# A change to a kernel

A Trainium2 kernel in raw Bass. Each change is traced through the code before it is run; then its result is given, and at the end why.

## The inputs

From the reference program:

~~~python
kernel_name = 'mk_adaln_ffn_d2_seqx_r8_70a462'
~~~

The reference program's inputs, by name, type and shape:

~~~text
x: float32 [128, 32, 256]
itok_B_1_198: int32 [128]
itok_Bx257_0_4111: int32 [128, 257]
itok_B_37_3939: int32 [128]
L0_cond_weights: float32 [200, 32, 32]
L0_ffn_gate_weight: float32 [8, 256]
L0_ffn_gate_lora_A: float32 [16, 256]
L0_ffn_gate_lora_B: float32 [8, 16]
L0_ffn_gate_up_proj: float32 [8, 256, 256]
L0_ffn_down_proj: float32 [8, 128, 256]
L0_ffn_gup_lora_A: float32 [8, 16, 256]
L0_ffn_gup_lora_B: float32 [8, 256, 16]
L0_ffn_down_lora_A: float32 [8, 16, 128]
L0_ffn_down_lora_B: float32 [8, 256, 16]
L1_cond_Wq: float32 [256, 256]
L1_cond_Wk: float32 [128, 256]
L1_cond_Wv: float32 [128, 256]
L1_cond_Wo: float32 [256, 256]
L1_cond_q_norm_scale: float32 [32]
L1_cond_k_norm_scale: float32 [32]
L1_cond_k_blocks: float32 [4112, 4, 16, 32]
L1_cond_v_blocks: float32 [4112, 4, 16, 32]
L1_ffn_w_router: float32 [2, 256]
L1_ffn_w_fc: float32 [2, 1024, 256]
L1_ffn_w_proj: float32 [2, 256, 1024]
~~~

## The kernel

This version passes the check below. Parts that the changes do not touch are left out, as marked.

~~~python
from contextlib import ExitStack
import numpy as np
import concourse.bass as bass
from concourse import mybir
from concourse.alu_op_type import AluOpType as ALU
F32 = mybir.dt.float32
I32 = mybir.dt.int32
ACT = mybir.ActivationFunctionType
AX = mybir.AxisListType
P = 128
B, T, D = 128, 32, 256
NT = B * T // P
BT = P // T
NX = 5
E0, I0, R0 = 8, 128, 16
E1, H1 = 2, 1024
N0 = (2 * B * T + E0 * (P - 1)) // P + 1
N1 = (B * T + E1 * (P - 1)) // P
H, G, HD = 8, 4, 32
KW = G * HD
BLK, NBLK, NPHYS = 16, 257, 4112
WIN = 128
NR = 11
NE = 3
QR = 4
KR = (WIN + T + QR - 1) // QR + 1
NK = QR * KR
OFF = WIN + QR - 2
KP = 64 + KR
RING = 8
KV_LAG = 10
NG = B // 8
NH = H + G
RW = D + 2
QK = NH * HD
SCALE = 256.0 ** -0.5
EPS = 1e-6
BIG = 65536.0
TWO_PI = 2 * np.pi
# ... lines 40 to 42 left out
def constants():
    at, cols, n = {}, [], 0
    p = np.arange(P)
    def put(name, a):
        nonlocal n
        a = np.broadcast_to(np.asarray(a, np.float32), (P, np.shape(a)[-1]))
        at[name] = (n, n + a.shape[1])
        cols.append(a)
        n += a.shape[1]
# ... lines 52 to 64 left out
    put("quad", np.tile(np.arange(QR), NR)[None, :])
# ... lines 66 to 73 left out
    def __init__(self, eng, sem):
        self.eng, self.sem, self.base, self.n = eng, sem, 0, 0
    def mark(self, ins):
        self.n += 1
        ins.then_inc(self.sem, 1)
    def join(self):
        self.eng.wait_ge(self.sem, self.base + self.n)
    def link(self, ins):
        self.mark(ins)
        self.join()
    def enter(self, k, per_round):
        self.start = self.base + self.n
        self.base, self.n, self.per_round = self.start + k * per_round, 0, per_round
    def leave(self, rounds):
        assert self.n == self.per_round, (self.n, self.per_round)
        self.base, self.n = self.start + rounds * self.per_round, 0
class Step:
    def __init__(self, s, r, q, n, unroll, full):
        self.s, self.r, self.q, self.n, self.unroll, self.full = s, r, q, n, unroll, full
    def has(self, off):
        return self.full or 0 <= self.s + off < self.n
    def slot(self, off=0):
        return (self.q + off) % self.unroll
    def turn(self, off=0):
        return self.r + (self.q + off) // self.unroll
def skewed(eng, n, unroll, lead, lag, chain=None, per_round=0):
    rounds = (n - lead - lag) // unroll
    for s in range(-lead, lag):
        yield Step(s, s // unroll, s % unroll, n, unroll, False)
    with eng.Fori(0, rounds) as k:
        if chain:
            chain.enter(k, per_round)
        for u in range(lag, lag + unroll):
            yield Step(k * unroll + u, k + u // unroll, u % unroll, n, unroll, True)
        if chain:
            chain.leave(rounds)
    for s in range(lag + rounds * unroll, n + lag):
        yield Step(s, s // unroll, s % unroll, n, unroll, False)
def unrolled(n, unroll, lead, lag):
    for s in range(-lead, n + lag):
        yield Step(s, s // unroll, s % unroll, n, unroll, False)
def wait(eng, sem, value):
    if isinstance(value, int):
        if value <= 0:
            return
    else:
        assert value.min_val >= 1, value.min_val
    eng.wait_ge(sem, value)
def col(ap, i, n=1):
    return ap[:, bass.ds(i, n)]
def build(nc, at, x, kv_lens, table, cond, consts, cond_w, gate_t, gate_a, gate_bt, gup, down, gup_a, gup_bt,
          down_a, down_bt, wqkv, wo, norm_scale, cache, router1, fc, proj, out):
    with ExitStack() as ctx:
        def sb(name, shape, dt=F32):
            return ctx.enter_context(nc.sbuf_tensor(name, shape, dt))
        def dram(name, shape, dt=F32):
            return nc.dram_tensor(name, shape, dt, kind="Internal").ap()
        def sem(name):
            return ctx.enter_context(nc.semaphore(name))
        def sems(name, n):
            return [sem(f"{name}{i}") for i in range(n)]
        bank = [ctx.enter_context(nc.psum_tensor(f"bank{i}", [P, 512], F32)) for i in range(8)]
# ... lines 136 to 142 left out
        rows = sb("rows", [P, NT * RW])
# ... lines 144 to 147 left out
        work = sb("work", [P, 10240])
        wqkv_sb = sb("wqkv_sb", [P, 2 * 512])
# ... lines 150 to 163 left out
        guard = sb("guard", [P, 2])
# ... lines 165 to 176 left out
        def c(name):
            a, b = at[name]
            return cst[:, a:b]
        ident = c("ident")
# ... lines 181 to 240 left out
        kv = [kvring[:, k * 1024:k * 1024 + 1024] for k in range(RING)]
        sc = [work[:, 8192 + k * 2 * NK:8192 + (k + 1) * 2 * NK] for k in range(2)]
        pr = [work[:, 8848 + k * 2 * NK:8848 + (k + 1) * 2 * NK] for k in range(2)]
        mn, sm, ri = ([work[:, 9504 + k * 8 + j * 4:9506 + k * 8 + j * 4] for j in range(2)] for k in range(3))
        pn = [work[:, k * 1024:k * 1024 + 1024] for k in range(4)]
        pen = [work[:, 4096 + k * 168:4096 + k * 168 + NK] for k in range(4)]
        kt = [work[:, 4800 + k * 2 * NK:4800 + (k + 1) * 2 * NK] for k in range(2)]
        pt = [wqkv_sb[0:KP, k * 512:k * 512 + 512] for k in range(2)]
        ot = [route[:, 1280 + k * 256:1536 + k * 256] for k in range(2)]
        qb = [cosine[:, k * 256:k * 256 + 256] for k in range(2)]
        junk = [sine[:, k * 256:k * 256 + 256] for k in range(2)]
        wdiff = wr1[:, 0:D]
        kbank, sbank, tbank, vbank = bank[0], [bank[1:3], bank[3:5]], bank[5], bank[6:8]
        s4_in = sems("kv_rows_in", RING)
        s4_qb = sems("att_q_in", 2)
        s4_pen = sems("att_penalty_in", 4)
        s4_rr = sem("att_ranks_read")
# ... lines 258 to 295 left out
        onehot0, onehot1 = route[:, 1024:1280], route[:, 1024:1024 + 2 * E1]
        def stage3_drained(eng):
            eng.wait_ge(s3_tq, NT)
            for k in range(4):
                eng.wait_ge(s3_st[k], 16 * NT // 4)
                eng.wait_ge(s3_sc[k], 16 * NT // 4)
        @block.sync
        def _(sp):
# ... lines 304 to 317 left out
            def store_y(g):
                sp.wait_ge(s1_yc, BT * g + BT)
                sp.dma_start(y_dram.rearrange("(i p) d -> p i d", p=P)[:, BT * g:BT * g + BT, :],
                             rows[:, BT * g * RW:(BT * g + BT) * RW].rearrange("p (i d) -> p i d", d=RW)[:, :, 0:D]).then_inc(s_yst, 16)
# ... lines 322 to 326 left out
            for g in range(NT // BT - 2, NT // BT):
                store_y(g)
            sp.dma_start(wqkv_sb[:], wqkv).then_inc(s_w, 16)
            sp.dma_start(wo_sb[:], wo).then_inc(s_w, 16)
            sp.dma_start(nscale[:], norm_scale).then_inc(s_w, 16)
# ... lines 332 to 351 left out
            for b in range(B):
                if b % BT == 0:
                    tile = b // BT
                    wait(sp, s4_s, BT * (tile - 1))
                    sp.dma_start(qb[tile % 2], qt[:, tile * 256:tile * 256 + 256]).then_inc(s4_qb[tile % 2], 16)
                offset = nc.s_assert_within(sp.value_load(offset_i[0:1, b:b + 1]), 0, OFF,
                                            skip_runtime_bounds_check_because="offsets lie in the table")
                wait(sp, s4_ttr, 2 * (b - 3))
                sp.dma_start(pen[b % 4], c("window")[:, bass.ds(offset, NK)]).then_inc(s4_pen[b % 4], 16)
            def fc_weights(tile):
                expert = nc.s_assert_within(sp.value_load(te1[0:1, tile:tile + 1]), 0, E1 - 1,
                                            skip_runtime_bounds_check_because="tile experts are clamped")
                wait(sp, s6_f, 2 * tile - 2)
                sp.dma_start(fc_s[tile % 2], fc[:, bass.ds(expert * 2048, 2048)]).then_inc(s6_fc[tile % 2], 16)
# ... lines 366 to 379 left out
        def _(pool):
            def gather(dst, src, index, done, bound=None):
                kw = {} if bound is None else {"bounds_check": bound, "oob_is_err": False}
                pool.indirect_dma_start(dst, None, src, bass.IndirectOffsetOnAxis(ap=index, axis=0), **kw).then_inc(done, 16)
            def scatter(dst, src, index, done, bound=None):
                kw = {} if bound is None else {"bounds_check": bound, "oob_is_err": False}
                pool.indirect_dma_start(dst, bass.IndirectOffsetOnAxis(ap=index, axis=0), src, None, **kw).then_inc(done, 16)
            pool.wait_ge(s_cond, 16)
            gather(cw_buffer, cond_w.rearrange("s c d -> s (c d)"), cond_i[:, 0:1], s_cwg)
            def stage_blocks(k):
                gather(block_buffer, cache_blocks, entry_i[:, k:k + 1], s_stg)
            def copy_blocks(k):
                pool.wait_ge(s_stg, 16 * (k + 1))
                pool.dma_start(copies_blocks[k], block_buffer).then_inc(s_stw, 16)
# ... lines 394 to 419 left out
            def cached(i):
                wait(pool, s4_pv, 2 * (i - RING + 1))
                gather(kv[i % RING], cache_quads, read_i[:, i:i + 1], s4_in[i % RING], NPHYS * BLK // QR - 1)
            def written(i):
                pool.wait_ge(s4_in[i % RING], 32 * (i // RING) + 16)
                gather(kv[i % RING], copies_quads, read_i[:, B // 2 + i:B // 2 + i + 1], s4_in[i % RING], NE * B * BLK // QR - 1)
            for k in range(4):
# ... lines 427 to 444 left out
            pool.wait_ge(s_zw1, 16)
            def scatter_tile(i):
                pool.wait_ge(s_slot, i // 2 + 2)
                pool.wait_ge(s4_wc, i + 1)
                scatter(slots1, rows[:, i * RW:i * RW + RW], slot_i[:, 2 * NT + i:2 * NT + i + 1], s_sc1)
            stage3_drained(pool)
# ... lines 451 to 453 left out
            for s in range(B + 20):
                i = s // 2 - 3 + RING
                if s % 2 == 0 and RING <= i < B // 2:
                    cached(i)
                if s % 2 == 1 and RING <= i - 1 < B // 2:
                    wait(pool, s4_pv, min(s - 4, B))
                    written(i - 1)
                if s % 8 in (6, 0) and s >= 22:
                    wait(pool, s4_tp, min(s - 2, B))
                    scatter_tile(2 * ((s - 22) // 8) + (s % 8 == 0))
# ... lines 464 to 466 left out
            for i in range(-2, N1):
                m = i + 2
                if m < N1:
                    pool.wait_ge(s6_in[m % 4], 16 * (m // 4) + 16)
                    wait(pool, s6_e, m - 3)
                    wait(pool, s6_st[m % 2], 16 * (m // 2 - 1))
                    pool.tensor_copy(meta[m % 4].bitcast(I32), ys[m % 4][:, D:RW].bitcast(I32)).then_inc(s6_m, 1)
                if 0 <= i + 1 < N1:
                    pool.wait_ge(s6_m, i + 2)
# ... lines 476 to 481 left out
        def _(act):
            ch = Chain(act, s_ac)
            for st in unrolled(NT, 4, 2, 1):
                if st.has(2):
                    tile = st.s + 2
                    act.wait_ge(s1_y, tile + 1)
                    act.activation(col(rows, tile * RW, D), bank[tile % 2][:, 0:D], ACT.Copy).then_inc(s1_yc, 1)
                if st.has(0):
                    act.wait_ge(s1_yt, st.s + 1)
# ... lines 491 to 513 left out
            for st in skewed(act, N0, 4, 3, 5):
# ... lines 515 to 519 left out
                if st.has(-3):
                    q = st.slot(-3) % 2
                    act.wait_ge(s2_ta, st.s - 2)
                    wait(act, s2_d, st.s - 4)
                    act.activation(hat[q], bank[4 + q][:, 0:P], ACT.Copy).then_inc(s2_tac, 1)
            act.wait_ge(s_ang, 1)
            act.activation(sine[:], sine[:], ACT.Sin).then_inc(s_rope, 1)
            act.activation(cosine[:], cosine[:], ACT.Sin).then_inc(s_rope, 1)
            for st in skewed(act, NT, 4, 2, 6):
                if st.has(1):
                    q = st.slot(1) % 2
                    act.wait_ge(s3_t, st.s + 2)
                    wait(act, s3_q, st.s)
                    act.activation(x1t[q], bank[q][:, 0:D], ACT.Copy).then_inc(s3_tc, 1)
                if st.has(-1):
                    q = st.slot(-1)
# ... lines 536 to 538 left out
                if st.has(-5):
                    act.wait_ge(s3_tq, st.s - 4)
                    act.activation(col(qt, (st.s - 5) * 2 * P, 2 * P).rearrange("p (b h t) -> p h b t", b=BT, h=2),
                                   bank[4 + st.slot(-5) % 2][:, 0:2 * P].rearrange("p (h b t) -> p h b t", h=2, b=BT),
                                   ACT.Copy, scale=-SCALE).then_inc(s3_tqc, 1)
                if st.has(-2):
                    q = st.slot(-2)
                    act.wait_ge(s3_q, st.s - 1)
                    wait(act, s3_sc[q], 16 * st.turn(-2))
                    act.activation(qkv[q][:, QK:512], pbank[q][:, QK:512], ACT.Copy).then_inc(s3_v, 1)
                    act.wait_ge(s3_ms, st.s - 1)
                    wait(act, s3_xn, st.s - 3)
                    act.activation(sd[q % 2], ms[q % 2], ACT.Sqrt, bias=c("eps"), scale=1.0 / HD).then_inc(s3_sd, 1)
            stage3_drained(act)
            for st in skewed(act, B, 8, 5, 12):
                if st.has(-3):
                    q = st.slot(-3) % 2
                    act.wait_ge(s4_tp, st.s - 2)
                    wait(act, s4_pv, st.s - 4)
                    act.activation(pt[q], tbank[0:KP, :], ACT.Copy).then_inc(s4_tpc, 1)
                if st.q % 4 == 3 and st.has(-7):
                    tile, t = 2 * st.turn(-7) + st.slot(-7) // 4, st.slot(-7) // 4
                    act.wait_ge(s4_pv, BT * (tile + 1))
                    act.activation(ot[t], vbank[t][:, 0:D], ACT.Copy).then_inc(s4_oc, 1)
                if st.q % 4 == 1 and st.has(-9):
                    tile, t = 2 * st.turn(-9) + st.slot(-9) // 4, st.slot(-9) // 4
                    act.wait_ge(s4_w, tile + 1)
                    act.activation(col(rows, tile * RW, D), vbank[t][:, D:2 * D], ACT.Copy).then_inc(s4_wc, 1)
                if st.has(2):
                    q = st.slot(2) % 2
                    act.wait_ge(s4_ttr, 2 * (st.s + 3))
                    wait(act, s4_pn, st.s + 1)
                    for g in range(2):
                        act.activation(pr[q][:, g * NK:g * NK + NK], sc[q][:, g * NK:g * NK + NK], ACT.Exp,
                                       bias=mn[q][:, g:g + 1], scale=-1.0, accum_out=sm[q][:, g:g + 1]).then_inc(s4_ex, 1)
            for st in skewed(act, 2 * N1, 8, 3, 2):
                if st.q % 2 == 1 and st.has(3):
                    tile, tile_slot, t = 4 * st.turn(3) + st.slot(3) // 2, st.slot(3) // 2, st.slot(3) // 2 % 2
                    act.wait_ge(s6_t, tile + 1)
                    wait(act, s6_f, 2 * tile - 2)
                    act.activation(yst[t], bank[7 * t][:, 0:D], ACT.Copy).then_inc(s6_tc, 1)
                    act.wait_ge(s6_m, tile + 1)
                    wait(act, s6_w, tile - 1)
                    act.activation(ew[t], meta[tile_slot][:, 1:2], ACT.Exp).then_inc(s6_e, 1)
                if st.has(2):
                    h = st.s + 2
                    act.wait_ge(s6_f, h + 1)
                    wait(act, s6_l, h - 1)
                    act.activation(half[st.slot(2) % 2], bank[1 + st.slot(2) % 2][:, :], ACT.Copy, scale=0.5).then_inc(s6_h, 1)
                    act.wait_ge(s6_l, h + 1)
                    wait(act, s6_p, h - 1)
                    act.activation(av[st.slot(2) % 2], lk[st.slot(2) % 2], ACT.Square).then_inc(s6_a, 1)
        @block.tensor
        def _(pe):
# ... lines 593 to 598 left out
            pe.wait_ge(s_diag, 1)
            pe.matmul(bank[6][:, :], c("ones"), diag, start=True, stop=True).then_inc(s_er, 1)
            pe.wait_ge(s1_bd, 16 * BT)
            pe.wait_ge(s_gatec, 1)
# ... lines 603 to 631 left out
            def fold(e):
                wait(pe, s_foldc, 2 * (e - 1))
                for h in range(2):
                    pe.matmul(bank[e % 2][:, h * 256:h * 256 + 256], lora_gup_a[:, e * D + h * P:e * D + h * P + P],
                              lora_gup_b[:, e * 256:e * 256 + 256], start=True, stop=True)
                pe.matmul(bank[2 + e % 2][:, 0:D], lora_down_a[:, e * I0:e * I0 + I0],
                          lora_down_b[:, e * D:e * D + D], start=True, stop=True).then_inc(s_fold, 1)
# ... lines 639 to 664 left out
            def turn_indices():
                pe.wait_ge(s_turn, 1)
                pe.wait_ge(s2_tac, N0)
                pe.transpose(bank[4][:, P:2 * P], dest_b, ident)
                for w in range(2):
                    pe.matmul(bank[4][:, 2 * P + w * B // 2:2 * P + (w + 1) * B // 2], in_pair[w], c("couple"), start=True, stop=True)
                pe.matmul(bank[4][:, 3 * P:4 * P], c("ones"), offset_diag, start=True, stop=True).then_inc(s_turned, 1)
                pe.wait_ge(s_idx, 1)
            pe.wait_ge(s_te0, 1)
            pe.wait_ge(s_folded, 2 * E0)
            def expert_of(te, tile, n):
                v = pe.value_load(te[0:1, bass.ds(tile, 1)])
                return nc.s_assert_within(v, 0, n - 1, skip_runtime_bounds_check_because="tile experts are clamped")
# ... lines 678 to 735 left out
            def group_ranks(g):
                pe.wait_ge(s_oh, g + 2)
                pe.matmul(kbank[:, 448:448 + 2 * E1], c("before"), onehot1, start=True, stop=False)
                pe.matmul(kbank[:, 448 + E1:448 + 2 * E1], c("ones"), onehot1[:, 0:E1], start=False, stop=True)
                for i in range(2):
                    mm = pe.matmul(kbank[:, 464:464 + E1], c("ones"), onehot1[:, i * E1:i * E1 + E1],
                                   start=(i == 0), stop=(i == 1))
                mm.then_inc(s_rank, 1)
            for st in skewed(pe, B, 16, 4, 19):
                if st.q % 2 == 0 and st.has(4):
                    q, pair = st.slot(4), 8 * st.turn(4) + st.slot(4) // 2
                    pe.wait_ge(s4_in[q // 2], 32 * st.turn(4) + 32)
                    wait(pe, s4_ktc, pair)
                    if st.q % 8 == 4 and st.has(-20):
                        pe.wait_ge(s4_rr, 2 * st.turn(-20) + st.slot(-20) // 8 + 1)
                    if st.q % 8 == 2 and st.has(-18):
                        group_ranks(2 * st.turn(-18) + st.slot(-18) // 8)
                    for r in range(QR):
                        mm = pe.transpose(kbank[:, r * KP:r * KP + KP], kv[q // 2][0:KP, r * 256:r * 256 + KW], ident[0:KP, 0:KP])
                    mm.then_inc(s4_kt, 1)
                elif st.q % 8 == 2 and st.has(-18):
                    pe.wait_ge(s4_ktc, B // 2)
                    pe.wait_ge(s4_rr, (st.s - 18) // 8)
                    group_ranks((st.s - 18) // 8)
                if st.has(3):
                    q, set_ = st.slot(3), st.slot(3) % 2
                    t, tile, pair = q // 4 % 2, 4 * st.turn(3) + q // 4, 8 * st.turn(3) + q // 2
                    pe.wait_ge(s4_ktc, pair + 1)
                    if q % 4 == 0:
                        pe.wait_ge(s4_qb[t], 16 * (2 * st.turn(3) + q // 8) + 16)
                    wait(pe, s4_ttr, 2 * (st.s + 2))
                    for g in range(G):
                        p0 = HD * g
                        mm = pe.matmul(sbank[set_][g // 2][64 * (g % 2):64 * (g % 2) + 64, 0:NK],
                                       qb[t][p0:p0 + HD, q % 4 * 64:q % 4 * 64 + 64],
                                       kt[q // 2 % 2][p0:p0 + HD, (q % 2) * NK:(q % 2) * NK + NK], start=True, stop=True)
                    mm.then_inc(s4_s, 1)
                if st.q % 4 == 0 and st.has(-8):
                    tile, t = 4 * st.turn(-8) + st.slot(-8) // 4, st.slot(-8) // 4 % 2
# ... lines 775 to 779 left out
                if st.has(-2):
                    q, couple = st.slot(-2), st.slot(-2) // 2 % 4
                    pe.wait_ge(s4_pn, st.s - q % 2)
                    wait(pe, s4_tpc, st.s - 2)
                    if st.has(-3):
                        wait(pe, s4_pv, st.s - 3)
                    if st.has(-3) and st.slot(-3) % 4 == 0:
                        wait(pe, s4_wc, 4 * st.turn(-3) + st.slot(-3) // 4 - 1)
                    for r in range(QR):
                        mm = pe.transpose(tbank[0:KP, r * P:r * P + P],
                                          pn[couple][:, (q % 2) * 512 + r * P:(q % 2) * 512 + r * P + KP], ident)
                    mm.then_inc(s4_tp, 1)
                if st.has(-3):
                    q, t, tile = st.slot(-3), st.slot(-3) // 4 % 2, 4 * st.turn(-3) + st.slot(-3) // 4
                    if not st.has(-2):
                        pe.wait_ge(s4_tpc, st.s - 2)
                        pe.wait_ge(s4_pv, st.s - 3)
                    for r in range(QR):
                        for g in range(2):
                            for j in range(2):
                                p0, k0 = HD * (2 * ((q + j) % 2) + g), 64 * j
                                mm = pe.matmul(vbank[t][p0:p0 + HD, 0:D].rearrange("p (h b t) -> p b h t", h=2, b=BT)[:, q % 4 - q % 2 + j, :, :],
                                               kv[q // 2][k0:k0 + KR, r * 256 + KW + p0:r * 256 + KW + p0 + HD],
                                               pt[q % 2][k0:k0 + KR, r * P + 64 * g:r * P + 64 * g + 64], start=(r == 0), stop=(r == QR - 1))
                    mm.then_inc(s4_pv, 1)
            pe.wait_ge(s_exp1, 16)
            pe.wait_ge(s_slot, NG + 2)
# ... lines 807 to 838 left out
        def _(dve):
# ... lines 840 to 874 left out
            def logit_rows(g):
                dve.wait_ge(s1_lt, g + 1)
                wait(dve, s1_lg, g - 1)
                dve.tensor_copy(lt[g % 2], bank[4][0:E0, :]).then_inc(s1_ltc, 1)
            def logits(g):
                dve.wait_ge(s1_lg, g + 1)
                dve.tensor_copy(logit0[:, g * BT * E0:(g + 1) * BT * E0], bank[5][:, 0:BT * E0]).then_inc(s1_lgc, 1)
            def by_expert(ap, n):
                return ap.rearrange("p (i e) -> p i e", e=n)
            buf = [route[:, 256 * k:256 * k + 256] for k in range(9)]
            b_eq, b_first, b_rest, b_second, _, b_incl, b_slot, b_prod, b_small = buf
            def best(logits, onehot, top, a, b):
                n = b - a
                by = lambda ap: by_expert(ap[:, a * E0:b * E0], E0)
                rev = c("rev8")[:, None, :].broadcast_to([P, n, E0])
                spread_top = lambda ap: ap[:, a:b, None].broadcast_to([P, n, E0])
                link(dve.tensor_reduce(top[:, a:b], by(logits), AX.X, ALU.max))
                link(dve.tensor_tensor(by(b_eq), by(logits), spread_top(top), ALU.is_equal))
                link(dve.tensor_tensor(by(b_eq), by(b_eq), rev, ALU.mult))
                link(dve.tensor_reduce(b_small[:, 96 + a:96 + b], by(b_eq), AX.X, ALU.max))
                link(dve.tensor_tensor(by(onehot), rev, spread_top(b_small[:, 96:128]), ALU.is_equal))
            def top_two(a, b):
                dve.wait_ge(s1_lgc, b // BT)
                part = lambda ap: ap[:, a * E0:b * E0]
                best(logit0[:], b_first, b_small[:, 0:32], a, b)
                link(dve.scalar_tensor_tensor(out=part(b_rest), in0=part(b_first), scalar=-1e30, in1=part(logit0[:]),
                                              op0=ALU.mult, op1=ALU.add))
                best(b_rest, b_second, b_small[:, 32:64], a, b)
                return dve.tensor_tensor(part(onehot0), part(b_first), part(b_second), ALU.add)
# ... lines 904 to 906 left out
            def match_blocks(a, b):
                for k in range(a, b):
                    ins = dve.scalar_tensor_tensor(out=match[:, k * NE * B:(k + 1) * NE * B], in0=entry_rows,
                                                   scalar=blocks[:, k:k + 1], in1=c("entry"), op0=ALU.is_equal, op1=ALU.mult)
                link(ins)
            def owners(a, b):
                link(dve.tensor_reduce(owner[:, a:b], match[:, a * NE * B:b * NE * B].rearrange("p (k e) -> p k e", k=b - a),
                                       AX.X, ALU.max))
# ... lines 915 to 959 left out
                ins = dve.tensor_tensor_scan(incl[:, :, e], c("ones")[:, 0:NT], total[:, :, e], 0.0, ALU.mult, ALU.add)
# ... lines 961 to 965 left out
            link(dve.tensor_tensor_scan(end, c("ones")[:, 0:E0], nt, 0.0, ALU.mult, ALU.add))
# ... lines 967 to 1011 left out
            def wrapped(a, part):
                if part in (0, 2):
                    bound, step, op = (float(np.pi), -TWO_PI, ALU.is_gt) if part == 0 else (float(-np.pi), TWO_PI, ALU.is_lt)
                    return dve.tensor_scalar(turns, a[:], bound, step, op, ALU.mult)
                if part in (1, 3):
                    return dve.tensor_tensor(a[:], a[:], turns, ALU.add)
                return dve.tensor_scalar(a[:], a[:], 3.1415925, -3.1415925, ALU.min, ALU.max)
# ... lines 1019 to 1123 left out
            for st in skewed(dve, NT, 4, 3, 7, ch, 16):
# ... lines 1125 to 1147 left out
                if st.has(3):
                    wait(dve, s3_t, st.s)
                    wait(dve, s3_st[qc], 16 * st.turn(3))
                    dve.scalar_tensor_tensor(out=x1s[qc], in0=og[qc][1], scalar=col(weight, tile + NT), in1=x1a,
                                             op0=ALU.mult, op1=ALU.add).then_inc(s3_c, 1)
                if st.has(-3):
# ... lines 1154 to 1160 left out
                    wait(dve, s3_tq, st.s - 6)
                    wait(dve, s3_sc[q4], 16 * st.turn(-3))
                    lo, hi = (lambda ap: ap.rearrange("p (h w f) -> p h w f", h=NH, w=2)[:, :, 0, :],
                              lambda ap: ap.rearrange("p (h w f) -> p h w f", h=NH, w=2)[:, :, 1, :])
# ... lines 1165 to 1173 left out
            for st in skewed(dve, B, 8, 4, 19, ch, 6):
                if st.has(1):
                    q = st.slot(1) % 2
                    dve.wait_ge(s4_ex, 2 * (st.s + 2))
                    dve.reciprocal(ri[q], sm[q]).then_inc(s4_ri, 1)
                if st.q % 2 == 0 and st.has(4):
                    pair, k = 4 * st.turn(4) + st.slot(4) // 2, st.slot(4) // 2 % 2
                    dve.wait_ge(s4_kt, pair + 1)
                    wait(dve, s4_s, 2 * pair - 2)
                    for j in range(2):
                        ins = dve.tensor_copy(kt[k][:, j * NK:j * NK + NK].rearrange("p (q r) -> p r q", r=QR),
                                              kbank[:, 0:QR * KP].rearrange("p (r x) -> p r x", r=QR)[:, :, 64 * j:64 * j + KR])
                    ins.then_inc(s4_ktc, 1)
                if st.q == 2 and st.has(-18):
                    g = st.turn(-18)
                    dve.wait_ge(s_rank, g + 2)
                    ranks1 = by_expert(kbank[:, 448:448 + 2 * E1], E1)
                    link(dve.tensor_tensor(by_expert(placed, E1), ranks1, counts[:, None, :].broadcast_to([P, 2, E1]), ALU.add))
                    dve.tensor_tensor(counts, counts, kbank[:, 464:464 + E1], ALU.add).then_inc(s4_rr, 1)
# ... lines 1193 to 1196 left out
                    link(dve.tensor_tensor(where, where, at1, ALU.subtract))
                    dve.tensor_copy(col(slot_i, 2 * NT + g * 2, 2), where).then_inc(s_slot, 1)
                if st.has(1):
                    q = st.slot(1) % 2
                    dve.wait_ge(s4_ri, st.s + 2)
                    couple, x = st.slot(1) // 2 % 4, 64 * q
                    if q == 0:
                        wait(dve, s4_tp, st.s - 5)
                    for g in range(2):
                        ins = dve.tensor_scalar(
                            pn[couple][:, (g + q) % 2 * 512:(g + q) % 2 * 512 + 512].rearrange("p (r x) -> p r x", r=QR)[:, :, x:x + KR],
                            pr[q][:, g * NK:g * NK + NK].rearrange("p (q r) -> p r q", r=QR), ri[q][:, g:g + 1], None, ALU.mult)
                    ins.then_inc(s4_pn, 1)
                if st.q % 4 == 3 and st.has(-11):
                    tile = 2 * st.turn(-11) + st.slot(-11) // 4
                    dve.wait_ge(s4_wc, tile + 1)
                    ch.mark(dve.scalar_tensor_tensor(out=junk[st.slot(-11) // 4], in0=col(rows, tile * RW, D), scalar=1.0, in1=wdiff,
                                                     op0=ALU.mult, op1=ALU.mult, accum_out=col(margins, tile)))
                if st.q == 0 and st.has(-16):
                    g = st.turn(-16)
# ... lines 1217 to 1223 left out
                if st.has(3):
                    q = st.slot(3) % 2
                    wait(dve, s4_ex, 2 * (st.s + 2))
                    dve.wait_ge(s4_s, st.s + 4)
                    dve.wait_ge(s4_pen[st.slot(3) % 4], 16 * (2 * st.turn(3) + st.slot(3) // 4) + 16)
                    dve.memset(guard[:, q:q + 1], 0.0)
                    for g in range(2):
                        dve.tensor_tensor_reduce(sc[q][:, g * NK:g * NK + NK], sbank[q][g][:, 0:NK], pen[st.slot(3) % 4],
                                                 1.0, 3e38, ALU.add, ALU.min, mn[q][:, g:g + 1]).then_inc(s4_ttr, 1)
# ... lines 1233 to 1235 left out
            for st in skewed(dve, 2 * N1, 4, 3, 4, ch, 2):
# ... lines 1237 to 1241 left out
                if st.q % 2 == 0 and st.has(0):
                    t, tile = st.q // 2, 2 * st.r + st.q // 2
                    dve.wait_ge(s6_e, tile + 1)
                    link(dve.tensor_scalar(wt[t], ew[t], 1.0, None, ALU.add))
                    dve.reciprocal(wt[t], wt[t]).then_inc(s6_w, 1)
                if st.q % 2 == 1 and st.has(0):
                    t, tile = st.q // 2, 2 * st.r + st.q // 2
# ... lines 1249 to 1254 left out
def kernel(**inputs):
# ... lines 1256 to 1258 left out
    def halves(w):
        return w.reshape(-1, P, w.shape[-1]).transpose(1, 0, 2).reshape(P, -1)
    consts, at = constants()
# ... lines 1262 to 1292 left out
    args = [nc.dram_tensor(f"in_{k}", v.shape, mybir.dt.from_np(v.dtype), kind="ExternalInput").ap()
            for k, v in arrays.items()]
    out = nc.dram_tensor("out_x", (B * T, D), F32, kind="ExternalOutput").ap()
# ... lines 1296 to 1298 left out
def norm_rows(q_scale, k_scale):
    row = np.concatenate([np.tile(q_scale, H), np.tile(k_scale, G)])
    return np.broadcast_to(row[None, :], (P, QK))
~~~

## The check

Each version is built for the chip and then run in the instruction-level simulator with its race detector on. The run must end, and the outputs must be finite and agree with the reference within bounds. A version can fail by a data race, a semaphore race, a deadlock, NaN or inf, wrong values, a read of memory that it has not written, or a refusal by the build. The simulator fills memory that was never written with NaN and refuses most reads of bytes that still belong to an earlier tile. The race detector takes semaphore waits and drains, with what follows from them, as order. Queue order serves between TensorE's matmuls and transposes, except in the row-tile case below; on another engine it does not order a compute instruction's write after an earlier compute instruction's read, whatever the distance. It also counts as data races, when nothing orders them, two engines on one PSUM bank and 32-partition quadrant, reads included; two matmuls from different row tiles of one tiling mode into one bank and quadrant; and two Pool instructions in which different Q7 cores both read or both write the same 16 partitions, the cores being counted from each operand's start partition. A wait on an engine's compute instruction covers its earlier compute instructions. Most reads of SBUF or PSUM bytes last written under another tensor's name are refused, padding included.

## Change 1, to the kernel above

~~~diff
--- before.py
+++ after.py
@@ -239,18 +239,19 @@
             "normed", "roped", "q_turned", "q_turned_copied"))
         pbank = [bank[2], bank[3], bank[6], bank[7]]
         kv = [kvring[:, k * 1024:k * 1024 + 1024] for k in range(RING)]
-        sc = [work[:, 8192 + k * 2 * NK:8192 + (k + 1) * 2 * NK] for k in range(2)]
-        pr = [work[:, 8848 + k * 2 * NK:8848 + (k + 1) * 2 * NK] for k in range(2)]
-        mn, sm, ri = ([work[:, 9504 + k * 8 + j * 4:9506 + k * 8 + j * 4] for j in range(2)] for k in range(3))
+        sc = [work[:, 5456 + k * 2 * NK:5456 + (k + 1) * 2 * NK] for k in range(4)]
+        pr = [work[:, 6768 + k * 2 * NK:6768 + (k + 1) * 2 * NK] for k in range(4)]
+        mn, sm, ri = ([work[:, 8080 + k * 8 + j * 4:8084 + k * 8 + j * 4] for j in range(2)] for k in range(3))
         pn = [work[:, k * 1024:k * 1024 + 1024] for k in range(4)]
         pen = [work[:, 4096 + k * 168:4096 + k * 168 + NK] for k in range(4)]
         kt = [work[:, 4800 + k * 2 * NK:4800 + (k + 1) * 2 * NK] for k in range(2)]
-        pt = [wqkv_sb[0:KP, k * 512:k * 512 + 512] for k in range(2)]
+        pt = [work[0:KP, 8192 + k * 512:8704 + k * 512] for k in range(4)]
         ot = [route[:, 1280 + k * 256:1536 + k * 256] for k in range(2)]
         qb = [cosine[:, k * 256:k * 256 + 256] for k in range(2)]
         junk = [sine[:, k * 256:k * 256 + 256] for k in range(2)]
         wdiff = wr1[:, 0:D]
-        kbank, sbank, tbank, vbank = bank[0], [bank[1:3], bank[3:5]], bank[5], bank[6:8]
+        kbank, sbank, tbank, rbank, vbank = bank[0], bank[1:3], bank[3:5], bank[5], bank[6:8]
+        NC = B // 2
         s4_in = sems("kv_rows_in", RING)
         s4_qb = sems("att_q_in", 2)
         s4_pen = sems("att_penalty_in", 4)
@@ -352,7 +353,7 @@
             for b in range(B):
                 if b % BT == 0:
                     tile = b // BT
-                    wait(sp, s4_s, BT * (tile - 1))
+                    wait(sp, s4_s, 2 * (tile - 1))
                     sp.dma_start(qb[tile % 2], qt[:, tile * 256:tile * 256 + 256]).then_inc(s4_qb[tile % 2], 16)
                 offset = nc.s_assert_within(sp.value_load(offset_i[0:1, b:b + 1]), 0, OFF,
                                             skip_runtime_bounds_check_because="offsets lie in the table")
@@ -451,16 +452,15 @@
             pool.wait_ge(s3_tqc, NT)
             for i in range(RING):
                 written(i)
-            for s in range(B + 20):
-                i = s // 2 - 3 + RING
-                if s % 2 == 0 and RING <= i < B // 2:
-                    cached(i)
-                if s % 2 == 1 and RING <= i - 1 < B // 2:
-                    wait(pool, s4_pv, min(s - 4, B))
-                    written(i - 1)
-                if s % 8 in (6, 0) and s >= 22:
-                    wait(pool, s4_tp, min(s - 2, B))
-                    scatter_tile(2 * ((s - 22) // 8) + (s % 8 == 0))
+            for s in range(4, NC + 12):
+                if s + 4 < NC:
+                    cached(s + 4)
+                if RING <= s + 3 < NC:
+                    pool.wait_ge(s4_kt, s + 2)
+                    written(s + 3)
+                if s >= 14 and s % 4 in (2, 3):
+                    wait(pool, s4_s, min(s + 2, NC))
+                    scatter_tile(2 * ((s - 14) // 4) + s % 4 - 2)
             for k in range(4):
                 pool.wait_ge(s3_st[k], 16 * NT // 4)
             token = lambda i: meta[i % 4][:, 0:1].bitcast(I32)
@@ -550,27 +550,33 @@
                     wait(act, s3_xn, st.s - 3)
                     act.activation(sd[q % 2], ms[q % 2], ACT.Sqrt, bias=c("eps"), scale=1.0 / HD).then_inc(s3_sd, 1)
             stage3_drained(act)
-            for st in skewed(act, B, 8, 5, 12):
-                if st.has(-3):
-                    q = st.slot(-3) % 2
-                    act.wait_ge(s4_tp, st.s - 2)
-                    wait(act, s4_pv, st.s - 4)
-                    act.activation(pt[q], tbank[0:KP, :], ACT.Copy).then_inc(s4_tpc, 1)
-                if st.q % 4 == 3 and st.has(-7):
-                    tile, t = 2 * st.turn(-7) + st.slot(-7) // 4, st.slot(-7) // 4
+            def exponentials(st, q):
+                k = 2 * (st.slot() % 2) + q
+                act.wait_ge(s4_ttr, 4 * st.s + 2 * q + 2)
+                if q == 0:
+                    wait(act, s4_pn, st.s - 1)
+                for g in range(2):
+                    act.activation(pr[k][:, g * NK:g * NK + NK], sc[k][:, g * NK:g * NK + NK], ACT.Exp,
+                                   bias=mn[k // 2][:, 2 * q + g:2 * q + g + 1], scale=-1.0,
+                                   accum_out=sm[k // 2][:, 2 * q + g:2 * q + g + 1]).then_inc(s4_ex, 1)
+            for st in skewed(act, NC, 8, 1, 8):
+                if st.q % 2 == 1 and st.has(-5):
+                    tile, t = 4 * st.turn(-5) + st.slot(-5) // 2, st.slot(-5) // 2 % 2
                     act.wait_ge(s4_pv, BT * (tile + 1))
                     act.activation(ot[t], vbank[t][:, 0:D], ACT.Copy).then_inc(s4_oc, 1)
-                if st.q % 4 == 1 and st.has(-9):
-                    tile, t = 2 * st.turn(-9) + st.slot(-9) // 4, st.slot(-9) // 4
+                if st.has(0):
+                    exponentials(st, 0)
+                if st.has(-2):
+                    wait(act, s4_pv, 2 * st.s - 6)
+                    for q in range(2):
+                        act.wait_ge(s4_tp, 2 * st.s - 3 + q)
+                        act.activation(pt[2 * (st.slot(-2) % 2) + q], tbank[q][0:KP, :], ACT.Copy).then_inc(s4_tpc, 1)
+                if st.has(0):
+                    exponentials(st, 1)
+                if st.q % 2 == 0 and st.has(-6):
+                    tile, t = 4 * st.turn(-6) + st.slot(-6) // 2, st.slot(-6) // 2 % 2
                     act.wait_ge(s4_w, tile + 1)
                     act.activation(col(rows, tile * RW, D), vbank[t][:, D:2 * D], ACT.Copy).then_inc(s4_wc, 1)
-                if st.has(2):
-                    q = st.slot(2) % 2
-                    act.wait_ge(s4_ttr, 2 * (st.s + 3))
-                    wait(act, s4_pn, st.s + 1)
-                    for g in range(2):
-                        act.activation(pr[q][:, g * NK:g * NK + NK], sc[q][:, g * NK:g * NK + NK], ACT.Exp,
-                                       bias=mn[q][:, g:g + 1], scale=-1.0, accum_out=sm[q][:, g:g + 1]).then_inc(s4_ex, 1)
             for st in skewed(act, 2 * N1, 8, 3, 2):
                 if st.q % 2 == 1 and st.has(3):
                     tile, tile_slot, t = 4 * st.turn(3) + st.slot(3) // 2, st.slot(3) // 2, st.slot(3) // 2 % 2
@@ -735,73 +741,73 @@
             pe.wait_ge(s3_tqc, NT)
             def group_ranks(g):
                 pe.wait_ge(s_oh, g + 2)
-                pe.matmul(kbank[:, 448:448 + 2 * E1], c("before"), onehot1, start=True, stop=False)
-                pe.matmul(kbank[:, 448 + E1:448 + 2 * E1], c("ones"), onehot1[:, 0:E1], start=False, stop=True)
+                wait(pe, s4_rr, g)
+                pe.matmul(rbank[:, 0:2 * E1], c("before"), onehot1, start=True, stop=False)
+                pe.matmul(rbank[:, E1:2 * E1], c("ones"), onehot1[:, 0:E1], start=False, stop=True)
                 for i in range(2):
-                    mm = pe.matmul(kbank[:, 464:464 + E1], c("ones"), onehot1[:, i * E1:i * E1 + E1],
+                    mm = pe.matmul(rbank[:, 16:16 + E1], c("ones"), onehot1[:, i * E1:i * E1 + E1],
                                    start=(i == 0), stop=(i == 1))
                 mm.then_inc(s_rank, 1)
-            for st in skewed(pe, B, 16, 4, 19):
-                if st.q % 2 == 0 and st.has(4):
-                    q, pair = st.slot(4), 8 * st.turn(4) + st.slot(4) // 2
-                    pe.wait_ge(s4_in[q // 2], 32 * st.turn(4) + 32)
-                    wait(pe, s4_ktc, pair)
-                    if st.q % 8 == 4 and st.has(-20):
-                        pe.wait_ge(s4_rr, 2 * st.turn(-20) + st.slot(-20) // 8 + 1)
-                    if st.q % 8 == 2 and st.has(-18):
-                        group_ranks(2 * st.turn(-18) + st.slot(-18) // 8)
+            for st in skewed(pe, NC, 8, 1, 13):
+                if st.has(1):
+                    q = st.slot(1)
+                    pe.wait_ge(s4_in[q], 32 * st.turn(1) + 32)
+                    wait(pe, s4_ktc, st.s + 1)
                     for r in range(QR):
-                        mm = pe.transpose(kbank[:, r * KP:r * KP + KP], kv[q // 2][0:KP, r * 256:r * 256 + KW], ident[0:KP, 0:KP])
+                        mm = pe.transpose(kbank[:, r * KP:r * KP + KP], kv[q][0:KP, r * 256:r * 256 + KW], ident[0:KP, 0:KP])
                     mm.then_inc(s4_kt, 1)
-                elif st.q % 8 == 2 and st.has(-18):
-                    pe.wait_ge(s4_ktc, B // 2)
-                    pe.wait_ge(s4_rr, (st.s - 18) // 8)
-                    group_ranks((st.s - 18) // 8)
-                if st.has(3):
-                    q, set_ = st.slot(3), st.slot(3) % 2
-                    t, tile, pair = q // 4 % 2, 4 * st.turn(3) + q // 4, 8 * st.turn(3) + q // 2
-                    pe.wait_ge(s4_ktc, pair + 1)
-                    if q % 4 == 0:
-                        pe.wait_ge(s4_qb[t], 16 * (2 * st.turn(3) + q // 8) + 16)
-                    wait(pe, s4_ttr, 2 * (st.s + 2))
-                    for g in range(G):
-                        p0 = HD * g
-                        mm = pe.matmul(sbank[set_][g // 2][64 * (g % 2):64 * (g % 2) + 64, 0:NK],
-                                       qb[t][p0:p0 + HD, q % 4 * 64:q % 4 * 64 + 64],
-                                       kt[q // 2 % 2][p0:p0 + HD, (q % 2) * NK:(q % 2) * NK + NK], start=True, stop=True)
-                    mm.then_inc(s4_s, 1)
-                if st.q % 4 == 0 and st.has(-8):
-                    tile, t = 4 * st.turn(-8) + st.slot(-8) // 4, st.slot(-8) // 4 % 2
+                if st.q % 4 == 0 and st.has(-12):
+                    group_ranks(2 * st.turn(-12) + st.slot(-12) // 4)
+                if st.q % 2 == 0 and st.has(-6):
+                    tile, t = 4 * st.turn(-6) + st.slot(-6) // 2, st.slot(-6) // 2 % 2
                     pe.wait_ge(s4_oc, tile + 1)
                     for h in range(2):
                         mm = pe.matmul(vbank[t][:, D:2 * D], ot[t][:, h * P:h * P + P], wo_sb[:, h * D:h * D + D],
                                        start=(h == 0), stop=(h == 1))
                     mm.then_inc(s4_w, 1)
                 if st.has(-2):
-                    q, couple = st.slot(-2), st.slot(-2) // 2 % 4
-                    pe.wait_ge(s4_pn, st.s - q % 2)
-                    wait(pe, s4_tpc, st.s - 2)
-                    if st.has(-3):
-                        wait(pe, s4_pv, st.s - 3)
-                    if st.has(-3) and st.slot(-3) % 4 == 0:
-                        wait(pe, s4_wc, 4 * st.turn(-3) + st.slot(-3) // 4 - 1)
-                    for r in range(QR):
-                        mm = pe.transpose(tbank[0:KP, r * P:r * P + P],
-                                          pn[couple][:, (q % 2) * 512 + r * P:(q % 2) * 512 + r * P + KP], ident)
-                    mm.then_inc(s4_tp, 1)
-                if st.has(-3):
-                    q, t, tile = st.slot(-3), st.slot(-3) // 4 % 2, 4 * st.turn(-3) + st.slot(-3) // 4
-                    if not st.has(-2):
-                        pe.wait_ge(s4_tpc, st.s - 2)
-                        pe.wait_ge(s4_pv, st.s - 3)
+                    pe.wait_ge(s4_pn, st.s - 1)
+                    if st.has(-3) and st.slot(-3) % 2 == 0:
+                        wait(pe, s4_wc, 4 * st.turn(-3) + st.slot(-3) // 2 - 1)
+                    for q in range(2):
+                        wait(pe, s4_tpc, 2 * st.s - 5 + q)
+                        for r in range(QR):
+                            mm = pe.transpose(tbank[q][0:KP, r * P:r * P + P],
+                                              pn[st.slot(-2) % 4][:, q * 512 + r * P:q * 512 + r * P + KP], ident)
+                        mm.then_inc(s4_tp, 1)
+                def values(st, q):
+                    n, x = st.slot(-3), st.slot(-3) % 2
+                    t = n // 2 % 2
                     for r in range(QR):
                         for g in range(2):
                             for j in range(2):
                                 p0, k0 = HD * (2 * ((q + j) % 2) + g), 64 * j
-                                mm = pe.matmul(vbank[t][p0:p0 + HD, 0:D].rearrange("p (h b t) -> p b h t", h=2, b=BT)[:, q % 4 - q % 2 + j, :, :],
-                                               kv[q // 2][k0:k0 + KR, r * 256 + KW + p0:r * 256 + KW + p0 + HD],
-                                               pt[q % 2][k0:k0 + KR, r * P + 64 * g:r * P + 64 * g + 64], start=(r == 0), stop=(r == QR - 1))
+                                mm = pe.matmul(vbank[t][p0:p0 + HD, 0:D].rearrange("p (h b t) -> p b h t", h=2, b=BT)[:, 2 * x + j, :, :],
+                                               kv[n][k0:k0 + KR, r * 256 + KW + p0:r * 256 + KW + p0 + HD],
+                                               pt[2 * x + q][k0:k0 + KR, r * P + 64 * g:r * P + 64 * g + 64], start=(r == 0), stop=(r == QR - 1))
                     mm.then_inc(s4_pv, 1)
+                if st.has(-3):
+                    if not st.has(-2):
+                        pe.wait_ge(s4_tpc, 2 * st.s - 4)
+                    values(st, 0)
+                if st.has(1):
+                    n, x = st.slot(1), st.slot(1) % 2
+                    t = n // 2 % 2
+                    pe.wait_ge(s4_ktc, st.s + 2)
+                    if x == 0:
+                        pe.wait_ge(s4_qb[t], 16 * (2 * st.turn(1) + n // 4) + 16)
+                    wait(pe, s4_ttr, 4 * (st.s + 1))
+                    for q in range(2):
+                        for g in range(G):
+                            p0 = HD * g
+                            mm = pe.matmul(sbank[g // 2][64 * (g % 2):64 * (g % 2) + 64, q * NK:q * NK + NK],
+                                           qb[t][p0:p0 + HD, (2 * x + q) * 64:(2 * x + q) * 64 + 64],
+                                           kt[x][p0:p0 + HD, q * NK:q * NK + NK], start=True, stop=True)
+                    mm.then_inc(s4_s, 1)
+                if st.has(-3):
+                    if not st.has(1):
+                        pe.wait_ge(s4_pv, 2 * st.s - 5)
+                    values(st, 1)
             pe.wait_ge(s_exp1, 16)
             pe.wait_ge(s_slot, NG + 2)
             for st in unrolled(2 * N1, 8, 4, 4):
@@ -1171,49 +1177,43 @@
             margins = b_small[:, 0:NT]
             link(dve.tensor_tensor(wdiff, wr1[:, D:2 * D], wr1[:, 0:D], ALU.subtract))
             link(dve.memset(counts, 0.0))
-            for st in skewed(dve, B, 8, 4, 19, ch, 6):
+            for st in skewed(dve, NC, 8, 1, 14, ch, 4 + 2 * 4):
+                x = st.q % 2
+                if st.has(0):
+                    dve.wait_ge(s4_s, st.s + 1)
+                    wait(dve, s4_ex, 4 * (st.s - 1))
+                    for q in range(2):
+                        k = 2 * x + q
+                        dve.wait_ge(s4_pen[k], 16 * (4 * st.r + st.q // 2) + 16)
+                        dve.memset(guard[:, q:q + 1], 0.0)
+                        for g in range(2):
+                            dve.tensor_tensor_reduce(sc[k][:, g * NK:g * NK + NK], sbank[g][:, q * NK:q * NK + NK], pen[k],
+                                                     1.0, 3e38, ALU.add, ALU.min, mn[x][:, 2 * q + g:2 * q + g + 1]).then_inc(s4_ttr, 1)
                 if st.has(1):
-                    q = st.slot(1) % 2
-                    dve.wait_ge(s4_ex, 2 * (st.s + 2))
-                    dve.reciprocal(ri[q], sm[q]).then_inc(s4_ri, 1)
-                if st.q % 2 == 0 and st.has(4):
-                    pair, k = 4 * st.turn(4) + st.slot(4) // 2, st.slot(4) // 2 % 2
-                    dve.wait_ge(s4_kt, pair + 1)
-                    wait(dve, s4_s, 2 * pair - 2)
+                    dve.wait_ge(s4_kt, st.s + 2)
                     for j in range(2):
-                        ins = dve.tensor_copy(kt[k][:, j * NK:j * NK + NK].rearrange("p (q r) -> p r q", r=QR),
+                        ins = dve.tensor_copy(kt[st.slot(1) % 2][:, j * NK:j * NK + NK].rearrange("p (q r) -> p r q", r=QR),
                                               kbank[:, 0:QR * KP].rearrange("p (r x) -> p r x", r=QR)[:, :, 64 * j:64 * j + KR])
                     ins.then_inc(s4_ktc, 1)
-                if st.q == 2 and st.has(-18):
-                    g = st.turn(-18)
+                if st.q % 4 == 1 and st.has(-13):
+                    g = 2 * st.turn(-13) + st.slot(-13) // 4
                     dve.wait_ge(s_rank, g + 2)
-                    ranks1 = by_expert(kbank[:, 448:448 + 2 * E1], E1)
+                    ranks1 = by_expert(rbank[:, 0:2 * E1], E1)
                     link(dve.tensor_tensor(by_expert(placed, E1), ranks1, counts[:, None, :].broadcast_to([P, 2, E1]), ALU.add))
-                    dve.tensor_tensor(counts, counts, kbank[:, 464:464 + E1], ALU.add).then_inc(s4_rr, 1)
+                    dve.tensor_tensor(counts, counts, rbank[:, 16:16 + E1], ALU.add).then_inc(s4_rr, 1)
                     link(dve.tensor_tensor(placed, placed, onehot1, ALU.mult))
                     at0, at1 = by_expert(placed, E1)[:, :, 0], by_expert(placed, E1)[:, :, 1]
                     link(dve.scalar_tensor_tensor(out=where, in0=by_expert(onehot1, E1)[:, :, 1], scalar=float(N1 * P - 1),
                                                   in1=at0, op0=ALU.mult, op1=ALU.add))
                     link(dve.tensor_tensor(where, where, at1, ALU.subtract))
                     dve.tensor_copy(col(slot_i, 2 * NT + g * 2, 2), where).then_inc(s_slot, 1)
-                if st.has(1):
-                    q = st.slot(1) % 2
-                    dve.wait_ge(s4_ri, st.s + 2)
-                    couple, x = st.slot(1) // 2 % 4, 64 * q
-                    if q == 0:
-                        wait(dve, s4_tp, st.s - 5)
-                    for g in range(2):
-                        ins = dve.tensor_scalar(
-                            pn[couple][:, (g + q) % 2 * 512:(g + q) % 2 * 512 + 512].rearrange("p (r x) -> p r x", r=QR)[:, :, x:x + KR],
-                            pr[q][:, g * NK:g * NK + NK].rearrange("p (q r) -> p r q", r=QR), ri[q][:, g:g + 1], None, ALU.mult)
-                    ins.then_inc(s4_pn, 1)
+                if st.q % 2 == 0 and st.has(-8):
+                    tile, t = 4 * st.turn(-8) + st.slot(-8) // 2, st.slot(-8) // 2 % 2
+                    dve.wait_ge(s4_wc, tile + 1)
+                    ch.mark(dve.scalar_tensor_tensor(out=junk[t], in0=col(rows, tile * RW, D), scalar=1.0, in1=wdiff,
+                                                     op0=ALU.mult, op1=ALU.mult, accum_out=col(margins, tile)))
                 if st.q % 4 == 3 and st.has(-11):
-                    tile = 2 * st.turn(-11) + st.slot(-11) // 4
-                    dve.wait_ge(s4_wc, tile + 1)
-                    ch.mark(dve.scalar_tensor_tensor(out=junk[st.slot(-11) // 4], in0=col(rows, tile * RW, D), scalar=1.0, in1=wdiff,
-                                                     op0=ALU.mult, op1=ALU.mult, accum_out=col(margins, tile)))
-                if st.q == 0 and st.has(-16):
-                    g = st.turn(-16)
+                    g = 2 * st.turn(-11) + st.slot(-11) // 4
                     oh1 = by_expert(onehot1, E1)
                     margin = col(margins, g * 2, 2)
                     ch.join()
@@ -1221,15 +1221,19 @@
                                              scalar=-1.0, in1=margin, op0=ALU.mult, op1=ALU.min)
                     dve.tensor_scalar(oh1[:, :, 0], margin, 0.0, None, ALU.is_le)
                     dve.tensor_scalar(oh1[:, :, 1], margin, 0.0, None, ALU.is_gt).then_inc(s_oh, 1)
-                if st.has(3):
-                    q = st.slot(3) % 2
-                    wait(dve, s4_ex, 2 * (st.s + 2))
-                    dve.wait_ge(s4_s, st.s + 4)
-                    dve.wait_ge(s4_pen[st.slot(3) % 4], 16 * (2 * st.turn(3) + st.slot(3) // 4) + 16)
-                    dve.memset(guard[:, q:q + 1], 0.0)
-                    for g in range(2):
-                        dve.tensor_tensor_reduce(sc[q][:, g * NK:g * NK + NK], sbank[q][g][:, 0:NK], pen[st.slot(3) % 4],
-                                                 1.0, 3e38, ALU.add, ALU.min, mn[q][:, g:g + 1]).then_inc(s4_ttr, 1)
+                if st.has(-1):
+                    n, y = st.slot(-1), st.slot(-1) % 2
+                    dve.wait_ge(s4_ex, 4 * st.s)
+                    dve.reciprocal(ri[y], sm[y]).then_inc(s4_ri, 1)
+                    wait(dve, s4_tp, 2 * st.s - 8)
+                    dve.wait_ge(s4_ri, st.s)
+                    for q in range(2):
+                        for g in range(2):
+                            ins = dve.tensor_scalar(
+                                pn[n % 4][:, (g + q) % 2 * 512:(g + q) % 2 * 512 + 512].rearrange("p (r x) -> p r x", r=QR)[:, :, 64 * q:64 * q + KR],
+                                pr[2 * y + q][:, g * NK:g * NK + NK].rearrange("p (q r) -> p r q", r=QR),
+                                ri[y][:, 2 * q + g:2 * q + g + 1], None, ALU.mult)
+                    ins.then_inc(s4_pn, 1)
             dve.wait_ge(s_slot, NG + 1)
             link(dve.tensor_scalar(b_small[:, 56:57], counts[:, 0:1], 1.0 / P, None, ALU.mult))
             dve.tensor_scalar(te1[:], c("tileno"), b_small[:, 56:57], None, ALU.is_ge).then_inc(s_slot, 1)
~~~

### Trace

1. Diff inventory.
- Names: `sc`, `pr` become four slots, `mn`/`sm`/`ri` are four wide, and `pt` moves to `work` with four slots. `sbank` is banks 1-2, `tbank` 3-4, and the new `rbank` is bank 5. `NC` = 64.
- SP: the `qb` wait counts pairs.
- Pool: the `cached`/`written`/`scatter_tile` loop runs per pair.
- ACT: `exponentials`, `pt` copies, `ot` and `rows` copies per pair.
- PE: transposes, ranks, output projection, `values`, scores per pair.
- DVE: the same stage per pair, with chain count 12.

2. Space. KR = 163//4+1 = 41, NK = 164, KP = 105. `kt` ends at 5456. `sc` covers 5456..6768, `pr` 6768..8080, the small ones 8080..8104, `pt` 8192..10240. `work` has 10240 columns, so nothing overlaps. The stage 3 layout of `work` is left out; ACT runs `stage3_drained(act)` first, which closes its `pt` and `pr` writes. The DVE prologue is left out.

3. Loop ranges.
- PE: rounds (64-14)//8 = 6, s = -1..12, 13..60, 61..76. In the loop s+1 ≤ 61 and s-12 ≥ 1.
- DVE: -1..13, 14..61, 62..77.
- ACT: -1..7, 8..55, 56..71.
- Ranks g = (s-12)/4 reach 15 at s=72. DVE ranks reach 15 at s=73, margins reach tile 31 at s=70. All 16 groups and 32 tiles occur.

4. Chain count. Each rank block has four `link`s, twice in eight steps; margin marks come four times: 12 = `4 + 2 * 4`. The partly unseen min line in the one-hot block ends in a single parenthesis, so it is not a link; the old count 4+2 = 6 agrees.

5. Keys. For pair p, PE step p-1 transposes after `wait(pe, s4_ktc, st.s + 1)` = p, so `kbank` has been read. DVE waits `s4_kt` p+1. Could `kt[p%2]` still be read by scores p-2? DVE has just waited `s4_s` = p, covering scores p-1. The four transposes fill 420 columns.

6. Scores. `wait(pe, s4_ttr, 4 * (st.s + 1))` = 4p frees the single bank pair. Two column ranges make 328 ≤ 512. Each bank half always gets the same row tile g, so no quadrant sees two row tiles. `start=True` for q=1 clears bits, not q=0's data. The `qb` wait is 16*(p//4)+16. SP refills `qb[tile%2]` at `s4_s` ≥ 2(tile-1), exactly the end of tile-2.

7. DVE reduction of pair s. `s4_ex` 4(s-1) covers pair s-2, the last reader of `sc` and `mn` in that slot. The penalty wait at s=9 is 16*(4+0)+16 = 80; b=18 is the fifth use of slot 2. Correct.

8. ACT exponentials. `s4_pn` ≥ s-1 covers pair s-2, so `pr` and `sm` are free. Is `ri[y]` rewritten while the multiplication of pair s-3 reads it? DVE waits `s4_ex` 4s, and ACT's pair s-1 itself waited `s4_pn` s-2, which includes pair s-3. Read after write goes through `s4_ri` s. `pn[n%4]` waits `s4_tp` 2s-8, the transposes of pair n-4. The padding positions are those of the old expression.

9. `tbank` and `pt`. PE waits `s4_tpc` 2s-5+q, the previous copy of that bank. ACT waits `s4_tp` 2(s-2)+1+q and `s4_pv` 2s-6, the end of pair s-4, the previous user of that `pt` pair. `values` needs `s4_tpc` 2s-4: the q=1 wait gives it, and the explicit one does at s=66.

10. `vbank`. Tile T starts at step 2T+3 after `s4_wc` T-1. ACT copies tile T with `s4_pv` 4(T+1) at step 2T+5, projection is at 2T+6, the second copy is at the end of step 2T+6. The projection clears bank bits only when no PV group is open there, because tile T+2 begins at 2T+7.

11. Row tiles in `values`. For q=0, j=0 writes quadrants 0,1 from row tile 0. For q=1, j=1 writes quadrants 0,1 of the same bank from row tile 64. The old `wait(pe, s4_pv, st.s - 3)` is gone. Does any wait cover q=0 before q=1 when `has(1)` holds? `s4_ktc` s+2 reaches back only to this step's key transposes, issued before `values(st, 0)`; `s4_ttr` reaches scores of step s-1. No semaphore covers it. What lies between is eight score matmuls in 32-row tiles, a different tiling mode from the 64-row one.

12. Between `values(st-1, 1)` and `values(st, 0)` lie the full-size transposes of P. At s=66, where `has(-2)` fails, the projection of tile 30 lies between. At s=63..66, where scores are gone, `pe.wait_ge(s4_pv, 2 * st.s - 5)` equals the count after q=0. The counted conflict is between row tiles of one tiling mode. The Trainium skill, on PSUM, also ties the collision to one tiling mode and, on TensorE, says matmuls start and complete in program order. Neither says outright that an intervening other mode separates the two. This stays the main open risk.

13. Ranks. `rbank` is separate; `wait(pe, s4_rr, g)` protects it from the DVE reads of g-1. `onehot1` is rewritten at DVE step 4g+11, after step 4g+9 waited `s_rank` for g-1. Its bank-5 stage 3 reader is closed by `pe.wait_ge(s3_tqc, NT)`. The unlinked copy of `where` is covered by the next block's first `link`.

14. Pool. `cached(s+4)` waits `s4_pv` 2(s-3), pair s-4, the previous user of that slot. `written(s+3)` follows its first half and `s4_kt` s+2, whose last pair s+1 was fetched at pool step s-2. Scatter: s=14 gives tile 0, s=75 gives tile 31. `s_slot` for g comes at DVE step 4g+13, while pairs through s+3 are already issued. No cycle.

15. Deadlock among engines at step s. Scores need TTR(s), which needs scores from step s-1. P transposes need `s4_pn` from DVE step s-1, which needs exponentials of ACT step s-2. `s4_tpc` 2s-4 comes from ACT step s-1. The `vbank` wait at 2T+3 needs the end of ACT step 2T+2, whose latest needs are TTR of DVE step 2T+2 and P transposes of PE step 2T+2. All point backwards. Totals for `s4_pv`, `s4_tp`, `s4_ttr` stay 128, 128, 256; `s4_s` and `s4_pn` halve and every printed wait on them is rescaled.

16. Weighing. No stale slot, wrong count or cycle appears. The riskiest access is the q=1 PV write into quadrants just written from the other row tile; the intervening score matmuls of another tiling mode, and the explicit `s4_pv` wait where they are absent, are what close it. The forecast is a pass, with a PSUM race as the alternative.

Verdict before the run: it passes the check (chance of passing: 71 in 100).

### Result

The version failed with a data race.

~~~text
PsumBankConflict: PSUM bank conflict (core 0): PE WRITE(bank6) and the earlier PE WRITE(bank6) both use PSUM bank 6, partitions 64-95, and nothing orders them: the earlier instruction is PE instruction #957 and engine PE is only synchronized with PE instructions through #935. PSUM collision: two Tensor Engine matmuls from different row tiles (stationary operands at SBUF partitions 64 and 0, tiling mode 64x32) write the same PSUM bank quadrant (partitions 64-95 and 64-95) without ordering. The PE array runs different row tiles of one tiling mode concurrently; on trn2 this is NRT error 1004 (PSUM_COLLISION) at 4 or more fp32 columns per matmul and silently wrong sums at 1-2 columns.
Prior Instruction I-8601 :  PE Matmult out=[dt.float32@bank6_set+32800:[[512, 32], [128, 2], [1, 32]]] in=[dt.float32@work_set+663936:[[10240, 41], [1, 64]], dt.float32@kvring_set+525248:[[8192, 41], [1, 32]]] start_tensor_calc=False stop_tensor_calc=True tile_size=(64, 32) tile_position=(64, 64) 
Current Instruction I-8615 :  PE Matmult out=[dt.float32@bank6_set+32768:[[512, 32], [128, 2], [1, 32]]] in=[dt.float32@work_set+8704:[[10240, 41], [1, 64]], dt.float32@kvring_set+192:[[8192, 41], [1, 32]]] start_tensor_calc=True stop_tensor_calc=False tile_size=(64, 32) tile_position=(0, 64) 
~~~

## Trying a fix

Step 11 found this: prior I-8601, PE #957, is `values(st, 0)`, j=1 from partition 64; current I-8615 is `values(st, 1)`, j=0 from partition 0, both on bank6, partitions 64-95. PE is synchronized only through #935. Step 12's boundary before `values(st, 0)` has the same gap; both need `s4_pv` waits.

~~~diff
--- before.py
+++ after.py
@@ -790,4 +790,5 @@
                     if not st.has(-2):
                         pe.wait_ge(s4_tpc, 2 * st.s - 4)
+                    wait(pe, s4_pv, 2 * st.s - 6)
                     values(st, 0)
                 if st.has(1):
@@ -806,6 +807,5 @@
                     mm.then_inc(s4_s, 1)
                 if st.has(-3):
-                    if not st.has(1):
-                        pe.wait_ge(s4_pv, 2 * st.s - 5)
+                    pe.wait_ge(s4_pv, 2 * st.s - 5)
                     values(st, 1)
             pe.wait_ge(s_exp1, 16)
~~~

Before `values(st, 0)` the count 2s-6 is every PV group through pair s-4; before `values(st, 1)` 2s-5 adds the first half of pair s-3. Both increments are already queued on PE, so neither wait can close a cycle, and at s=3 the first is skipped. No buffer or count moves. The remaining risk is a second fault, likely in left-out prologue or stage 3 lines, that the first one hid. Chance of passing: 85 in 100.

The patched version passed the check.

The pass confirms that the two `s4_pv` waits together close the reported conflict and that no further fault shows in the check; the patched version was not run on a chip. It cures the fault. No run tested the wait with `2 * st.s - 6` alone, so its need rests on the code. Each `values` half now waits for the half before it. At odd s the first wait is more than the rule asks, since `values(st-1, 1)` and `values(st, 0)` then write different banks. The regrouping per pair stays whole.

## Why change 1 failed

The rule comes from the stated check: queue order serves between TensorE's matmuls and transposes, "except in the row-tile case below". Matmuls of another tiling mode queued in between are not counted as order. `p0 = HD * (2 * ((q + j) % 2) + g)` swaps row tiles over the quadrants between q=0 and q=1, so each boundary between halves on one bank needs a wait or a drain.

The old kernel had `wait(pe, s4_pv, st.s - 3)` before the P transposes of each batch row that had an earlier row to finish, and `pe.wait_ge(s4_pv, st.s - 3)` once the transposes had run out.

On a chip, the Trainium skill on PSUM measures error 1004 or wrong sums for two row tiles of one mode. Whether harm follows here, with matmuls of another mode in between, is unclear and was not run.

The trace in hindsight. Step 11 found the boundary between the two halves and the missing order: "No semaphore covers it." Step 12 then let intervening matmuls of another mode stand in for a wait, and step 16 called them "what close it". That was assumed, not shown. Program order of starts and completions, cited in step 12, does not meet the check's exception for row tiles.

Step 12 also named the second place, `values(st-1, 1)` before `values(st, 0)`, and left it as an open risk with no wait that covers the first of the two. Pairs 2T and 2T+1 use one `vbank`: j=1 of the first pair's second half writes quadrants 0 and 1 from row tile 64, and j=0 of the second pair's first half writes them from row tile 0. The wait on `s4_tpc` reaches only transposes issued before `values(st-1, 1)`. The patched version orders this with `2 * st.s - 6`.

To carry over. When a change regroups row-tiled matmuls, check each pair of different row tiles of one tiling mode that write one PSUM bank and quadrant for a semaphore wait or a drain covering the first; matmuls of another mode queued between them are not counted as order.
